# A change to a kernel

A Trainium2 kernel in raw Bass. Each change is traced through the code before it is run; then its result is given, and at the end why.

## The inputs

The reference program's inputs, by name, type and shape:

~~~text
x: float32 [12500, 256]
src: int32 [200000]
dst: int32 [200000]
edge_weight: float32 [200000]
L0_gnn_W: float32 [2, 4, 256, 32]
L0_gnn_b: float32 [2, 4, 32]
L0_gnn_att: float32 [1, 4, 64]
L0_gnn_scale: float32 [2, 4, 32]
L0_gnn_offset: float32 [2, 4, 32]
L1_gnn_W_msg: float32 [512, 256]
L1_gnn_b_msg: float32 [256]
L1_gnn_W_upd: float32 [512, 256]
L1_gnn_b_upd: float32 [256]
L1_gnn_gamma: float32 [256]
L1_gnn_beta: float32 [256]
~~~

## The kernel

This version passes the check below. Parts that the changes do not touch are left out, as marked.

~~~python
import concourse.bass as bass
from concourse import mybir
from contextlib import ExitStack
f32 = mybir.dt.float32
i32 = mybir.dt.int32
bf16 = mybir.dt.bfloat16
ALU = mybir.AluOpType
ACT = mybir.ActivationFunctionType
AX = mybir.AxisListType
N = 12500
E = 200000
NT = 98
NP = 49
# ... lines 14 to 46 left out
U_EDGE = {"u0": 12, "u1": 12}
# ... lines 48 to 50 left out
U_MID = U_X1 + 2
U_FIN = 5 + 2 * U_NORM
FIRSTS = [(2, c0, min(c0 + 4, NC)) for c0 in range(0, NC, 4)]
TABS = [(kind, c0, min(c0 + 4, NC)) for kind in range(2) for c0 in range(0, NC, 4)]
SHARED = {"b_" + n: ("s_" + m, NB) for n, m in (("hs", "oh"), ("me", "pr"), ("mm", "rk"), ("rc", "L"), ("rv", "F"), ("s2", "O"), ("sc", "lb"),
                                                ("sq", "ev"), ("var", "e2"), ("xc", "eq"), ("z", "or"), ("y", "pay"))}
SHARED.update({"d_xt" + g: ("a_xt" + g, 16 * (13 if g == "0" else 12)) for g in "012"})
SHARED.update({"f_" + n: ("d_" + m, NP) for n, m in (("oh", "ar"), ("m", "hs"), ("acc", "me"), ("ag", "xc"), ("qe", "rv"),
                                                     ("ot", "s2"), ("re", "sc"), ("sq", "z"))})
SHARED.update({"g_" + n: ("d_" + m, NP) for n, m in (("re", "re"), ("at", "lk"), ("tr", "u"), ("mm", "mm"), ("sq", "sq"), ("add", "x"),
                                                     ("r1", "rc"), ("v1", "var"), ("h", "as"))})
SHARED.update({"g_gm": ("a_gm", NP)})
SHARED.update({"g_" + n: ("b_" + n, NP) for n in ("rn", "sr", "r2", "v2")})
SHARED.update({"g_" + n: ("b_" + m, 2 * NP) for n, m in (("n1", "nm"), ("b1", "bn"), ("a1", "ag"))})
SHARED.update({f"f_g{g + 4}": (f"e_g{g}", 64 * ((NG - g + 3) // 4)) for g in range(4)})
SHARED.update({"ump": ("u0p", 2 * 1600), "u1p": ("e_d", NG), "ufp": ("tp", 1 + len(TABS)), "umv": ("tb", T_DONE), "u_w": ("u_l", 96)})
def wait(e, sem, v):
    if isinstance(v, int):
        if v > 0:
            e.wait_ge(sem, v)
    else:
        e.wait_ge(sem, v)
def drive(e, total, u, body, head=1, tail=0):
    for j in range(total):
        body(j, j % u, j // u)
def looped(e, total, body, tail=0):
    body(0, 0, 0)
    with e.Fori(1, total - tail) as i:
        body(i, 0, i)
    for j in range(total - tail, total):
        body(j, 0, j)
def owned(g):
    for j in (g // 8 - 1, g // 8):
        if 0 <= j < NP and g - 8 * j < 12:
            yield j, g - 8 * j
LAST_ROW = [33 * (p + 1) + 11 for p in range(NP)]
FIRST_B = [-(-n // 4) + 1 for n in LAST_ROW]
B_STEPS = 22
E_END = FIRST_B[NP - 1] + B_STEPS
# ... lines 90 to 99 stand in the diff
def uses(i, g, d, u):
    return i + ((g - d) // u + 1)
def gate(e, s):
    e.sem_inc(s, 1)
def uses2(i, g, d):
    return i * 2 + ((g - d) // 2 + 1)
def known(j, *conditions):
    return isinstance(j, int) and any(f(j) for f in conditions)
def gnn(nc, x, xT, src, dst, srcB, dstB, ewB, dst0, W0, b0, att, scale, offset, Wm, bm, Wu, bu, gam, bet, cst, out):
    ctx = ExitStack()
    with ctx:
        def sb(name, shape, dt=f32):
            return ctx.enter_context(nc.sbuf_tensor(name, shape, dt))
        sems = {}
        def S(name):
            name = SHARED[name][0] if name in SHARED else name
            if name not in sems:
                sems[name] = ctx.enter_context(nc.semaphore("q_" + name))
            return sems[name]
        def base(name):
            return SHARED[name][1] if name in SHARED else 0
        def waitn(e, name, v):
            if not isinstance(v, int) or v > 0:
                e.wait_ge(S(name), v + base(name))
        def dram(name, shape, dt=f32):
            return nc.dram_tensor(name, shape, dt).ap()
        srcT = dram("d_src", (CROWS, 128), i32)
        dstT = dram("d_dst", (CROWS, 128), i32)
        d_tile = dram("d_tile", (NC, 128), i32)
        d_t = dram("d_t", (NROW, 256))
        d_l = dram("d_l", ((ZROW + 1) * 256,))
        rows_l = d_l.rearrange("(a b) -> a b", b=256)
        runs_l = d_l.rearrange("(a b c) -> a b c", b=CAP, c=2)
        acc0 = dram("d_acc0", (NROW + 128, 256))
        acc1 = dram("d_acc1", (NROW + 128, 256))
        d_xp = dram("d_xp", (NROW, 256))
        d_x1 = dram("d_x1", (NROW, 256))
        d_p = dram("d_p", (NROW, 256))
        d_q = dram("d_q", (NROW, 256))
# ... lines 139 to 169 left out
        def carve(buf, start=0):
            at = [start]
            def take(*shape):
# ... lines 173 to 175 left out
                v = buf[:, at[0]:at[0] + n]
                at[0] += n
                assert at[0] <= buf.shape[1], at[0]
# ... lines 179 to 240 left out
        before = take(100)
        diag = take(100)
        thr, first, rows, part, lower, flag, wide = (take(1) for _ in range(7))
# ... lines 244 to 342 left out
        def stored_p(e):
            e.wait_ge(S("b_s3"), 16 * NP)
        def stored_b(e):
            stored_own(e)
            stored_p(e)
            e.wait_ge(S("b_s1"), 16 * NP)
            e.wait_ge(S("b_s4"), 16 * NP)
# ... lines 350 to 358 left out
        def _(e):
# ... lines 360 to 394 left out
            def loadt(p, buf, j, g):
                waitn(e, p + "_mm", j - 3)
                if known(j, lambda j: j == NP - 1):
# ... lines 398 to 404 left out
            e.wait_ge(s_A, A_TILE)
            e.dma_start(d_tile.rearrange("c p -> p c"), tI, allow_slow_non_contiguous=True).then_inc(s_tl, 16)
            e.wait_ge(s_tl, 16)
            e.dma_start(trow[:, :], d_tile).then_inc(s_tl, 16)
            e.wait_ge(s_A, A_LOC)
            e.dma_start(d_loc.rearrange("(c p) n -> p c n", p=128), gD).then_inc(S("lc"), 16)
            def load(j, g, i):
                if j + 2 < NP:
                    loadt("a", XT0, j + 2, g + 2)
                q = j - 3
                if q >= 0:
                    waitn(e, "a_gm", q + 1)
                    e.dma_start(pair(d_t, q), TS[q % 4]).then_inc(S(f"a_ts{q % 4}"), 16)
            drive(e, NP + 3, 4, load, tail=5)
            e.wait_ge(S("tb"), T_TILE)
            e.wait_ge(s_tl, 32)
            e.dma_start(d_tile.rearrange("c p -> p c"), tIe, allow_slow_non_contiguous=True).then_inc(s_tl, 16)
            e.wait_ge(s_tl, 48)
            e.dma_start(trowE[:, :], d_tile).then_inc(s_tl, 16)
            e.wait_ge(S("tb"), T_DONE)
            def columns(j):
                waitn(e, "d_mm", j - 2)
                n = 256 if j < NP - 1 else 128 + LASTR
                e.dma_start(XT0B[j % 3][:, :, 0:n], xT.rearrange("(k p) n -> p k n", p=128)[:, :, j * 256:j * 256 + n])\
                 .then_inc(S(f"d_xt{j % 3}"), 16)
            columns(0)
            columns(1)
            for g in range(E_END):
                for j, o in owned(g):
                    if o == 0 and j + 2 < NP:
                        columns(j + 2)
                    if o == 5:
                        waitn(e, f"d_st{j % 2}", 16 * (j // 2))
                        if j < NP - 1:
                            e.dma_start(X0[j % 2], pair(x, j)).then_inc(S(f"d_in{j % 2}"), 16)
                        else:
                            e.dma_start(X0[j % 2][:, 0, :], x[j * 256:j * 256 + 128, :]).then_inc(S(f"d_in{j % 2}"), 16)
                            e.dma_start(X0[j % 2][0:LASTR, 1, :], x[j * 256 + 128:N, :]).then_inc(S(f"d_in{j % 2}"), 16)
# ... lines 443 to 449 stand in the diff
                        e.dma_start(X1[p % 2], pair(d_xp, p)).then_inc(S(f"b_in{p % 2}"), 16)
                    if o == 14:
                        waitn(e, "b_xb", p + 1)
                        e.dma_start(pair(d_x1, p), X1[p % 2]).then_inc(S("b_s1"), 16)
                    if o == 17:
                        waitn(e, "b_pq", 3 * p + 1)
                        e.dma_start(pair(d_p, p), PB).then_inc(S("b_s3"), 16)
                    if o == 21:
                        waitn(e, "b_pq", 3 * p + 3)
                        e.dma_start(pair(d_u, p), PB).then_inc(S("b_s4"), 16)
            stored_b(e)
            waitn(e, "b_x", NP)
            e.dma_start(WUB, Wu[256:512, :].rearrange("(k p) n -> p k n", p=128)).then_inc(s_w, 16)
            e.dma_start(GM, gam.rearrange("(a n) -> a n", a=1).to_broadcast([128, 256])).then_inc(s_w, 16)
            e.wait_ge(S("lc"), 16)
            def spread(j):
                waitn(e, "f_ot", j - 2)
                e.dma_start(LBC[j % 3], d_loc[4 * j:4 * j + 4, :].rearrange("(o a) b -> o (a b)", o=1).to_broadcast([128, 512]))\
                 .then_inc(S(f"f_l{j % 3}"), 16)
            spread(0)
            spread(1)
# ... lines 471 to 477 stand in the diff
                    if o == 7:
                        waitn(e, "g_add", p)
                        e.dma_start(XR, pair(d_x1, p)).then_inc(S("g_x"), 16)
                    if o == 17:
                        waitn(e, "g_n2", 2 * (p + 1))
                        if p < NP - 1:
                            e.dma_start(pair(out, p), UH[p % 3]).then_inc(S(f"g_st{p % 3}"), 16)
                        else:
                            e.dma_start(out[p * 256:p * 256 + 128, :], UH[p % 3][:, 0, :]).then_inc(S(f"g_st{p % 3}"), 16)
                            e.dma_start(out[p * 256 + 128:N, :], UH[p % 3][0:LASTR, 1, :]).then_inc(S(f"g_st{p % 3}"), 16)
            finished(e)
        @block.gpsimd
        def _(e):
            e.memset(zer[:, :], 0.0).then_inc(s_pad, 1)
            e.memset(padi, -1).then_inc(s_pad, 1)
            e.memset(ones[:, :], 1.0).then_inc(s_pad, 1)
            e.wait_ge(s_A, A_ROW)
            e.indirect_dma_start(out=row_i[0:NT + 1, :], out_offset=None, in_=dst.rearrange("(p c) -> p c", p=125),
                                 in_offset=bass.IndirectOffsetOnAxis(ap=ri[0:NT + 1, :], axis=0)).then_inc(S("Ar"), 16)
            e.wait_ge(s_tab, 16 * 8)
            e.wait_ge(s_A, A_CHUNK)
            for k, (t, d) in enumerate(((dstF, gD.bitcast(i32)), (srcF, gS.bitcast(i32)))):
                for cc in range(NC):
                    e.indirect_dma_start(out=d[:, cc, :], out_offset=None, in_=t,
                                         in_offset=bass.IndirectOffsetOnAxis(ap=cI[:, cc:cc + 1], axis=1)).then_inc(S(f"Ag{k}"), 16)
            e.wait_ge(s_w, 16 * 13)
            e.wait_ge(S("s_prep"), S_PREP)
            e.wait_ge(S("s_lz"), 32)
            def sort(j, g, i, a):
                h = g % 2
                if not done(j, NB, 3):
                    q = 1 - h
                    ev, tk, rec = EV[q][0:NT], TK[q][0:NT], REC[(g - 3) % 4][0:NT]
                    waitn(e, "s_ev", j - 2)
                    e.tensor_tensor(tk, ev[:, 0:2 * CAP], ev[:, 2 * CAP:4 * CAP], ALU.add).then_inc(S("s_k0"), 1)
                    e.tensor_scalar(offi[(g - 3) % 4][0:NT, :], run[0:NT, :], lim[0:NT, :], None, ALU.min).then_inc(S("s_k1"), 1)
                    e.tensor_scalar(cm[0:NT, :], cm[0:NT, :], ev[:, 5 * CAP:5 * CAP + 1], None, ALU.max).then_inc(S("s_k1"), 1)
                    waitn(e, "s_k1", (j - 3) * 3 + 1)
# ... lines 516 to 545 left out
            waitn(e, "d_x", NP)
# ... lines 547 to 613 left out
        def _(e):
# ... lines 615 to 624 left out
            def sort(j, g, i, a):
# ... lines 626 to 644 left out
                if 0 <= q < NP:
# ... lines 646 to 681 left out
                if o == 7:
                    waitn(e, "d_var", j + 1)
                    e.activation(SD(j), sm(j % 2, 56, 8), ACT.Sqrt).then_inc(S("d_sq"), 1)
            def node(p, o):
                if o == 3:
                    waitn(e, "b_rv", p)
                    waitn(e, "b_xc", p + 1)
                    e.activation(SQ1, XC1, ACT.Square).then_inc(S("b_s2"), 1)
                if o == 5:
                    waitn(e, "b_var", p + 1)
                    e.activation(sb2(p, 64, 8), sb2(p, 56, 8), ACT.Sqrt).then_inc(S("b_sq"), 1)
                if o == 10:
                    waitn(e, "b_v2", p + 1)
                    e.activation(sb2(p, 100, 2), sb2(p, 98, 2), ACT.Sqrt).then_inc(S("b_sr"), 1)
                if o == 12:
                    waitn(e, "b_xb", p)
                    waitn(e, "b_tr", p)
                    waitn(e, "b_rn", p + 1)
                    for b in range(2):
                        e.activation(XN[:, b, :], X1[p % 2][:, b, :], ACT.Identity,
                                     bias=sb2(p, 104 + b, 1), scale=sb2(p, 102 + b, 1)).then_inc(S("b_nm"), 1)
                if o == 14:
                    waitn(e, "b_mm", 3 * p)
                    waitn(e, "b_tr", p + 1)
                    e.activation(XT1, q4(PS[3][:, :]), ACT.Copy).then_inc(S("b_xt"), 1)
                if o == 16:
                    waitn(e, "b_s4", 16 * p)
                    waitn(e, "b_mm", 3 * p + 1)
                    e.activation(PB, q2(PS[3][:, :]), ACT.Copy).then_inc(S("b_pq"), 1)
                if o == 18:
                    waitn(e, "b_mm", 3 * p + 2)
                    e.activation(big[:, 2 * p + 1:2 * p + 3, :], q2(PS[3][:, :]), ACT.Copy).then_inc(S("b_pq"), 1)
                if o == 20:
                    waitn(e, "b_s3", 16 * (p + 1))
                    waitn(e, "b_mm", 3 * p + 3)
                    e.activation(PB, q2(PS[3][:, :]), ACT.Copy).then_inc(S("b_pq"), 1)
            for g in range(E_END):
                if g <= NG:
# ... lines 720 to 726 stand in the diff
                waitn(e, "f_ag", 2 * (j - 3))
                for k in range(4):
                    s = e.activation(OH1[j % 4][:, k, :], iota, ACT.Square, bias=tabN[:, j, k:k + 1])
                s.then_inc(S("f_sq"), 1)
                waitn(e, "f_sq", j + 1)
                e.activation(OH1[j % 4], OH1[j % 4], ACT.Relu, scale=-1.0, bias=1.0).then_inc(S("f_oh"), 1)
            onehot(0)
            def node1(p, o):
                u = UH[p % 3]
                if o == 1:
                    waitn(e, "g_mm", p)
                    waitn(e, "g_tr", p + 1)
                    for b in range(2):
                        a = e.activation(AT[:, 2 * b:2 * b + 2, :], q4(PG[:, :])[:, 2 * b:2 * b + 2, :], ACT.Copy,
                                         scale=has[:, 2 * p + b:2 * p + b + 1])
                    a.then_inc(S("g_at"), 1)
                if o == 4:
                    waitn(e, "g_h", p + 1)
                    e.activation(u, u, ACT.Relu).then_inc(S("g_re"), 1)
                if o == 7:
                    waitn(e, "g_v1", p + 1)
                    e.activation(sm(p, 100, 2), sm(p, 98, 2), ACT.Sqrt).then_inc(S("g_sq"), 1)
                if o == 9:
                    waitn(e, "g_a1", 2 * (p + 1))
                    waitn(e, "g_rn", p + 1)
                    for b in range(2):
                        e.activation(u[:, b, :], u[:, b, :], ACT.Identity,
                                     bias=sm(p, 104 + b, 1), scale=sm(p, 102 + b, 1)).then_inc(S("g_n1"), 1)
                if o == 14:
                    waitn(e, "g_v2", p + 1)
                    e.activation(sm(p, 50, 2), sm(p, 48, 2), ACT.Sqrt).then_inc(S("g_sr"), 1)
                if o == 16:
                    waitn(e, "g_rm", p + 1)
                    for b in range(2):
                        e.activation(u[:, b, :], u[:, b, :], ACT.Identity,
                                     bias=sm(p, 54 + b, 1), scale=sm(p, 52 + b, 1)).then_inc(S("g_n2"), 1)
# ... lines 763 to 773 stand in the diff
            e.wait_ge(s_A, A_M)
            e.matmul(PS[6][0:NT + 1, 0:1], before[0:125, 0:NT + 1], ones[0:125, 0:1], start=True, stop=True).then_inc(s_Ap, 1)
            e.wait_ge(s_const, 16)
            e.wait_ge(s_A, A_CNT)
            e.matmul(PS[7][:, 0:NT + 1], ones[0:NT + 1, :], diag[0:NT + 1, 0:NT + 1], start=True, stop=True)
            e.matmul(PS[7][:, NT + 1:NT + 2], ones[0:125, :], flag[0:125, :], start=True, stop=True).then_inc(s_Ap, 1)
            for n, (kind, c0, c1) in enumerate(TABS + FIRSTS):
                if c0 == 0 and kind < 2:
                    e.wait_ge(s_A, (A_LOC, A_LOC + 1)[kind])
                wait(e, s_At, n - 1)
                for cc in range(c0, c1):
                    v = (gD, gS)[kind][:, cc, :] if kind < 2 else nf[:, cc:cc + 1].to_broadcast([128, 128])
                    m = e.transpose(PS[n % 2][:, (cc - c0) * 128:(cc - c0 + 1) * 128], v, ident)
                m.then_inc(s_Ap, 1)
            e.wait_ge(s_w, 16 * 13)
            e.wait_ge(s_A, A_BIAS)
            def bias(o, n):
                return e.matmul(o, onesb[0:3, :], b3[0:3, n, :], start=False, stop=True)
            def half(o, t, b, c0, n):
                for k in range(2):
                    e.matmul(o, t[:, k, b * 128:(b + 1) * 128], w0[:, k, c0:c0 + 128], start=(k == 0), stop=False)
                return e.matmul(o, onesb[0:3, :], b3[0:3, 0, c0:c0 + 128], start=False, stop=True)
            e.wait_ge(S("s_prep"), S_PREP)
            e.wait_ge(s_At, len(TABS + FIRSTS))
            def sort(j, g, i, a):
                h = g % 2
                if not done(j, NB):
                    waitn(e, "s_lb", j - 1)
                    t = tfp[0:LANES, j * COLS:j * COLS + COLS, 0]
                    b15 = [LANES, COLS, COLS - 1]
                    o = grid(PS[h][:, 256:496], COLS - 1)
                    e.matmul(o, idb[0:LANES, :], t[:, 0:COLS - 1].unsqueeze(1).to_broadcast(b15), start=True, stop=False)
                    e.matmul(o, ngb[0:LANES, :], t.unsqueeze(2).to_broadcast(b15), start=False, stop=False)
                    e.matmul(o, idb[0:LANES, :], msk[0:LANES], start=False, stop=True)
                    waitn(e, "s_oh", j + 1)
                    for k in range(COLS):
                        m = e.matmul(PS[h][:, 0:NT], ltb[0:LANES, :], OHS[g][0:LANES, k * NT:(k + 1) * NT],
                                     start=(k == 0), stop=(k == COLS - 1))
                    m.then_inc(S("s_L"), 1)
# ... lines 813 to 851 left out
                    waitn(e, "d_x", j - 1)
                    waitn(e, f"d_xt{j % 3}", 16 * (j // 3 + 1))
                    for b in range(2):
                        m = half(PS[1 + j % 2][:, b * 128:(b + 1) * 128], XT0B[j % 3], b, 0, 0)
                    m.then_inc(S("d_mm"), 1)
            def node(p, o):
                if o == 13:
                    waitn(e, "b_pq", 3 * p)
                    waitn(e, "b_xt", p)
                    waitn(e, "b_nm", 2 * (p + 1))
                    for b in range(2):
                        for k in range(2):
                            m = e.transpose(PS[3][:, (2 * b + k) * 128:(2 * b + k + 1) * 128], XN[:, b, k * 128:(k + 1) * 128], ident)
                    m.then_inc(S("b_tr"), 1)
                if o in (15, 17, 19):
                    n = (o - 15) // 2
                    waitn(e, "b_xt", p + 1)
                    waitn(e, "b_pq", 3 * p + n)
                    for b in range(2):
                        v = PS[3][:, b * 256:b * 256 + 256]
                        for k in range(2):
                            w = wut[:, k, :] if n == 2 else wm[:, k, n * 256:n * 256 + 256]
                            m = e.matmul(v, XT1[:, 2 * b + k, :], w, start=(k == 0), stop=(n == k == 1))
                        if n != 1:
                            m = bias(v, 1 + n // 2)
                    m.then_inc(S("b_mm"), 1)
            def edge0(j, g, i):
                if not done(j, NG, 1):
                    q = (g - 1) % 2
                    waitn(e, "e_acc", 4 * (j - 2))
                    waitn(e, "e_oh", j)
                    waitn(e, "e_sw", j)
                    for k in range(4):
                        m = e.matmul(PS[4 + 2 * q + k // 2][:, (k % 2) * 256:(k % 2) * 256 + 256],
                                     OH[q][:, k, :], GB[(g - 1) % 4][:, k, :], start=True, stop=True)
                    m.then_inc(S("e_d"), 1)
            for g in range(E_END):
                if g <= NG:
# ... lines 890 to 896 stand in the diff
            def edge1(j):
                if 2 <= j < NG + 2:
                    waitn(e, "f_re", j - 1)
                    waitn(e, "f_oh", j - 1)
                    for h in range(2):
                        H = 2 * (j - 2) + h
                        waitn(e, "f_acc", 2 * (H - 3))
                        for k in range(2):
                            m = e.matmul(turn(H, AB)[:, k * 256:k * 256 + 256], OH1[(j - 2) % 4][:, 2 * h + k, :],
                                         G1[(j - 2) % 8][:, 2 * h + k, :], start=True, stop=True)
                        m.then_inc(S("f_ag"), 1)
                if j < NG:
                    e.load(regs, four(trow, j))
                    ts = [e.snap(r, min_val=0, max_val=NT - 1) for r in regs]
                    waitn(e, "f_ot", j + 1)
                    for h in range(2):
                        H = 2 * j + h
                        waitn(e, "f_m", H - 2)
                        for k in range(2):
                            m = e.matmul(turn(H, QB)[:, k * 256:k * 256 + 256], OT1[j % 2][:, 2 * h + k, :],
                                         big[:, ts[2 * h + k] + 1, :], start=True, stop=True)
                        m.then_inc(S("f_qe"), 1)
            def node1(p, o):
                if o == 0:
                    waitn(e, "g_h", p)
                    waitn(e, "f_acc", min(LAST_ROW[p], 4 * NG))
                    for b in range(2):
                        for k in range(2):
                            m = e.transpose(PG[:, (2 * b + k) * 128:(2 * b + k + 1) * 128], big[:, 2 * p + b, k * 128:(k + 1) * 128], ident)
                    m.then_inc(S("g_tr"), 1)
                if o == 2:
                    waitn(e, "g_at", p + 1)
                    if p == 0:
                        e.wait_ge(s_w, 16 * 15)
                    for b in range(2):
                        for k in range(2):
                            m = e.matmul(PG[:, b * 256:(b + 1) * 256], AT[:, 2 * b + k, :], WUB[:, k, :], start=(k == 0), stop=(k == 1))
# ... lines 934 to 940 stand in the diff
                    def one(j, g, i):
                        waitn(e, name + "v", j * U_EDGE[name] + 1)
                        e.transpose(PS[0][0:LANES, 0:LANES], ukf[0:LANES, :].to_broadcast([LANES, LANES]), ident[0:LANES, 0:LANES])\
                         .then_inc(S(name + "p"), 1)
                        waitn(e, name + "v", j * U_EDGE[name] + U_EDGE[name] - 1)
                        e.matmul(PS[1][0:LANES, 0:256], uE[0:LANES, 0:LANES], uM[0:LANES, :], start=True, stop=True)\
                         .then_inc(S(name + "p"), 1)
                    looped(e, 1600, one)
                edges("u0")
                e.wait_ge(S("u_l"), 96)
                def middle(j, g, i):
                    waitn(e, "umv", j * U_MID + U_X1)
                    for k in range(2):
                        m = e.transpose(PS[2][:, k * 128:(k + 1) * 128], vN[:, k * 128:(k + 1) * 128], ident)
                    m.then_inc(S("ump"), 1)
                    waitn(e, "umv", j * U_MID + U_MID - 1)
                    for k in range(2):
                        e.matmul(PS[3][:, :], vT[:, k * 128:(k + 1) * 128], wm[:, k, :], start=(k == 0), stop=False)
                    bias(PS[3][:, 0:256], 1).then_inc(S("ump"), 1)
                looped(e, NT, middle)
                edges("u1")
                waitn(e, "u_w", 32)
                def final(j, g, i):
                    waitn(e, "u_m", 32 * (NT + 1 + j))
                    for k in range(2):
                        e.transpose(PS[4][:, k * 128:(k + 1) * 128], vX[:, k * 128:(k + 1) * 128], ident)
                    for k in range(2):
                        m = e.transpose(PS[4][:, (2 + k) * 128:(3 + k) * 128], vA[:, k * 128:(k + 1) * 128], ident)
                    m.then_inc(S("ufp"), 1)
                    waitn(e, "ufv", j * U_FIN + 1)
                    for k in range(4):
                        e.matmul(PS[5][:, 0:256], vPQ[:, k * 128:(k + 1) * 128], WU[:, k, :], start=(k == 0), stop=False)
                    bias(PS[5][:, 0:256], 2).then_inc(S("ufp"), 1)
                looped(e, NT, final)
            unsorted(e, "pe_u", slow)
        @block.vector
        def _(e):
            n = [0]
# ... lines 979 to 985 left out
            A1(e.tensor_copy(first[0:125, :], dst_i[0:125, 0:1]))
            A1(e.tensor_scalar(before[0:125, :], c[0:125, C_IO:C_IO + 100], 128.0, first[0:125, :], ALU.mult, ALU.is_gt))
# ... lines 988 to 1102 left out
            def sort(j, g, i, a):
# ... lines 1104 to 1115 left out
                if 0 <= q < NP:
# ... lines 1117 to 1133 left out
                if 0 <= q < NP:
# ... lines 1135 to 1143 left out
                if 0 <= q < NP:
# ... lines 1145 to 1215 left out
            def own(j, o):
# ... lines 1217 to 1244 left out
                if o == 9:
                    waitn(e, f"d_in{j % 2}", 16 * (j // 2 + 1) + (16 if j == NP - 1 else 0))
# ... lines 1247 to 1276 left out
                    e.tensor_reduce(bh(sb2(p, 48, 8)), h4(SQ1), AX.X, ALU.add).then_inc(S("b_rv"), 1)
                    waitn(e, "b_rv", p + 1)
                    e.tensor_scalar(sb2(p, 56, 8), sb2(p, 48, 8), 1.0 / 32, 1e-9, ALU.mult, ALU.add).then_inc(S("b_var"), 1)
                if o == 6:
                    waitn(e, "b_sq", p + 1)
                    e.reciprocal(sb2(p, 72, 8), sb2(p, 64, 8)).then_inc(S("b_rc"), 1)
                    waitn(e, "b_sc", p)
                    waitn(e, "b_rc", p + 1)
                    e.tensor_tensor(h4(Z1), h4(XC1), bh(sb2(p, 72, 8)).unsqueeze(3).to_broadcast(hb), ALU.mult).then_inc(S("b_z"), 1)
                if o == 7:
                    waitn(e, "b_z", p + 1)
                    waitn(e, "b_v", p + 1)
                    e.tensor_tensor(YB, Z1, bc2(scb[:, 128:256]), ALU.mult).then_inc(S("b_sc"), 1)
                x1 = X1[p % 2]
                if o == 8:
                    waitn(e, f"b_in{p % 2}", 16 * (p // 2 + 1))
                    waitn(e, "b_sc", p + 1)
                    e.tensor_tensor(x1[:, :, 128:256], x1[:, :, 128:256], YB, ALU.add).then_inc(S("b_x"), 1)
                    waitn(e, "b_x", p + 1)
                    for b in range(2):
                        e.bn_stats(sb2(p, 80 + 6 * b, 6), x1[:, b, :]).then_inc(S("b_bn"), 1)
                mv = sb2(p, 92, 4).rearrange("p (b t) -> p b t", t=2)
                if o == 9:
                    waitn(e, "b_bn", 2 * (p + 1))
                    for b in range(2):
                        e.bn_aggr(sb2(p, 92 + 2 * b, 2), sb2(p, 80 + 6 * b, 6)).then_inc(S("b_ag"), 1)
                    waitn(e, "b_ag", 2 * (p + 1))
                    e.tensor_scalar(sb2(p, 98, 2), mv[:, :, 1], 1e-5, None, ALU.add).then_inc(S("b_v2"), 1)
                if o == 11:
                    waitn(e, "b_sr", p + 1)
                    e.reciprocal(sb2(p, 102, 2), sb2(p, 100, 2)).then_inc(S("b_r2"), 1)
                    waitn(e, "b_r2", p + 1)
                    e.scalar_tensor_tensor(sb2(p, 104, 2), mv[:, :, 0], -1.0, sb2(p, 102, 2), ALU.mult, ALU.mult).then_inc(S("b_rn"), 1)
                if o == 13:
                    waitn(e, "b_nm", 2 * (p + 1))
                    e.tensor_tensor(x1, XN, bc2(bbt[:, :]), ALU.add).then_inc(S("b_xb"), 1)
            e.wait_ge(S("w2"), 32)
            for g in range(E_END):
                if g <= NG + 1:
# ... lines 1316 to 1322 stand in the diff
            stored_b(e)
            def fits(j):
                waitn(e, f"f_l{j % 3}", 16 * (j // 3 + 1))
                waitn(e, "f_qe", 2 * (j - 1))
                e.tensor_scalar(OT1[j % 2].rearrange("p a b -> p (a b)"), LBC[j % 3], c[:, C_PID:C_PID + 1], None, ALU.is_equal)\
                 .then_inc(S("f_ot"), 1)
            fits(0)
            def tiles(j):
                if not 3 <= j < NG + 3:
                    return None
                e.load(regs, four(trow, j - 3))
                return [e.snap(r, min_val=0, max_val=NT - 1) for r in regs]
            def add(j, ts, k):
                if ts:
                    H = 2 * (j - 3) + k // 2
                    waitn(e, "f_ag", H + 1)
                    waitn(e, "f_acc", (j - 3) * 4 + k)
                    e.scalar_tensor_tensor(big[:, ts[k], :], big[:, ts[k], :], tabK[:, j - 3, k:k + 1],
                                           turn(H, AB)[:, (k % 2) * 256:(k % 2) * 256 + 256],
                                           ALU.mult, ALU.add).then_inc(S("f_acc"), 1)
            def message(j):
                if j < NG:
                    waitn(e, f"f_g{j % 8}", 64 * (j // 8 + 1))
                    for h in range(2):
                        waitn(e, "f_qe", 2 * j + h + 1)
                        v = G1[j % 8][:, 2 * h:2 * h + 2, :]
                        e.tensor_tensor(v, v, q2(turn(2 * j + h, QB)[:, :]), ALU.add).then_inc(S("f_m"), 1)
            def node1(p, o):
                u = UH[p % 3]
                if o == 3:
                    waitn(e, f"g_in{p % 3}", 16 * (p // 3 + 1))
                    waitn(e, "g_mm", p + 1)
                    e.tensor_tensor(u, u, q2(PG[:, :]), ALU.add).then_inc(S("g_h"), 1)
                if o in (5, 12):
                    waitn(e, "g_re" if o == 5 else "g_add", p + 1)
                    for b in range(2):
                        e.bn_stats(sm(p, 80 + 6 * b if o == 5 else 6 * b, 6), u[:, b, :]).then_inc(S("g_b1" if o == 5 else "g_b2"), 1)
                if o in (6, 13):
                    at, frm, to, n = (92, 80, 98, "1") if o == 6 else (12, 0, 48, "2")
                    waitn(e, "g_b" + n, 2 * (p + 1))
                    for b in range(2):
                        e.bn_aggr(sm(p, at + 2 * b, 2), sm(p, frm + 6 * b, 6)).then_inc(S("g_a" + n), 1)
                    waitn(e, "g_a" + n, 2 * (p + 1))
                    e.tensor_scalar(sm(p, to, 2), sm(p, at, 4).rearrange("p (b t) -> p b t", t=2)[:, :, 1], 1e-5, None,
                                    ALU.add).then_inc(S("g_v" + n), 1)
                if o in (8, 15):
                    at, sq, rc, rn, names = (92, 100, 102, 104, ("g_sq", "g_r1", "g_rn")) if o == 8 else (12, 50, 52, 54, ("g_sr", "g_r2", "g_rm"))
                    waitn(e, names[0], p + 1)
                    e.reciprocal(sm(p, rc, 2), sm(p, sq, 2)).then_inc(S(names[1]), 1)
                    waitn(e, names[1], p + 1)
                    e.scalar_tensor_tensor(sm(p, rn, 2), sm(p, at, 4).rearrange("p (b t) -> p b t", t=2)[:, :, 0], -1.0,
                                           sm(p, rc, 2), ALU.mult, ALU.mult).then_inc(S(names[2]), 1)
                if o == 10:
                    if p == 0:
                        e.wait_ge(s_w, 16 * 15)
                    waitn(e, "g_n1", 2 * (p + 1))
                    e.tensor_tensor(u, u, bc2(GM), ALU.mult).then_inc(S("g_gm"), 1)
                if o == 11:
                    e.wait_ge(S("g_x"), 16 * (p + 1))
                    waitn(e, "g_gm", p + 1)
                    e.tensor_tensor(u, u, XR, ALU.add).then_inc(S("g_add"), 1)
            for g in range(F_END):
                ts = tiles(g)
                add(g, ts, 0)
# ... lines 1387 to 1397 stand in the diff
                message(g)
            def slow():
                e.wait_ge(S("u_l"), 96)
                def counted(name, j, per):
                    at = [0]
                    def U(ins):
                        at[0] += 1
                        ins.then_inc(S(name), 1)
                        waitn(e, name, j * per + at[0])
                        go(e)
                    return U, at
                def rsqrt(U, v, y, t):
                    U(e.tensor_scalar(t.bitcast(i32), v.bitcast(i32), 1, None, ALU.arith_shift_right))
                    U(e.tensor_scalar(y.bitcast(i32), t.bitcast(i32), -1.0, 1597463007.0, ALU.mult, ALU.add))
                    for _ in range(4):
                        U(e.tensor_tensor(t, y, y, ALU.mult))
                        U(e.tensor_tensor(t, t, v, ALU.mult))
                        U(e.tensor_scalar(t, t, -0.5, 1.5, ALU.mult, ALU.add))
                        U(e.tensor_tensor(y, y, t, ALU.mult))
                def norm(U, buf, to, n, eps):
                    w = 256 // n
                    b = [128, n, w]
                    def heads(v):
                        return v[:, 0:256].rearrange("p (h d) -> p h d", h=n)
                    def wide(v):
                        return v[:, 0:n].unsqueeze(2).to_broadcast(b)
                    U(e.tensor_reduce(v1[:, 0:n], heads(buf), AX.X, ALU.add))
                    U(e.tensor_scalar(v1[:, 0:n], v1[:, 0:n], 1.0 / w, None, ALU.mult))
                    U(e.tensor_tensor(heads(vC), heads(buf), wide(v1), ALU.subtract))
                    U(e.tensor_tensor(vS, vC, vC, ALU.mult))
                    U(e.tensor_reduce(v2[:, 0:n], heads(vS), AX.X, ALU.add))
                    U(e.tensor_scalar(v3[:, 0:n], v2[:, 0:n], 1.0 / w, eps, ALU.mult, ALU.add))
                    rsqrt(U, v3[:, 0:n], v4[:, 0:n], v5[:, 0:n])
                    U(e.tensor_tensor(heads(to), heads(vC), wide(v4), ALU.mult))
                def edges(name, key, other):
                    def one(j, g, i):
                        U, at = counted(name + "v", j, U_EDGE[name])
                        waitn(e, name + "s", 16 * j)
# ... lines 1436 to 1441 left out
                        assert at[0] == U_KEYS[name]
# ... lines 1443 to 1460 left out
                        assert at[0] == U_EDGE[name], at
                    looped(e, 1600, one)
                edges("u0", uS, uD)
                def middle(j, g, i):
                    U, at = counted("umv", j, U_MID)
# ... lines 1466 to 1484 left out
                    assert at[0] == U_X1, at
# ... lines 1486 to 1491 left out
                    assert at[0] == U_MID, at
                looped(e, NT, middle)
                edges("u1", uD, uS)
                def final(j, g, i):
                    U, at = counted("ufv", j, U_FIN)
# ... lines 1497 to 1507 left out
                    assert at[0] == U_FIN, at
# ... lines 1509 to 1524 left out
def kernel(**inputs):
# ... lines 1526 to 1535 left out
    for name in _INS:
        a = _np.ascontiguousarray(laid[name] if name in laid else inputs[name])
        arrays[f"in_{name}_dram"] = a
        args.append(nc.dram_tensor(f"in_{name}_dram", a.shape, _mybir.dt.from_np(a.dtype), kind="ExternalInput").ap())
    a = constants()
    arrays["in_cst_dram"] = a
    args.append(nc.dram_tensor("in_cst_dram", a.shape, _mybir.dt.from_np(a.dtype), kind="ExternalInput").ap())
    args.append(nc.dram_tensor("out_0_dram", (N, 256), f32, kind="ExternalOutput").ap())
# ... lines 1544 to 1546 left out
~~~

## The check

Each version is built for the chip and then run in the instruction-level simulator with its race detector on. The run must end, and the outputs must be finite and agree with the reference within bounds. A version can fail by a data race, a semaphore race, a deadlock, NaN or inf, wrong values, a read of memory that it has not written, or a refusal by the build. The simulator fills memory that was never written with NaN and refuses most reads of bytes that still belong to an earlier tile. The race detector takes semaphore waits and drains, with what follows from them, as order. Queue order serves between TensorE's matmuls and transposes, except in the row-tile case below; on another engine it does not order a compute instruction's write after an earlier compute instruction's read, whatever the distance. It also counts as data races, when nothing orders them, two engines on one PSUM bank and 32-partition quadrant, reads included; two matmuls from different row tiles of one tiling mode into one bank and quadrant; and two Pool instructions in which different Q7 cores both read or both write the same 16 partitions, the cores being counted from each operand's start partition. A wait on an engine's compute instruction covers its earlier compute instructions. Most reads of SBUF or PSUM bytes last written under another tensor's name are refused, padding included.

## Change 1, to the kernel above

~~~diff
--- before.py
+++ after.py
@@ -90,10 +90,18 @@
 FIRST_F = [-(-n // 4) + 3 for n in LAST_ROW]
 F_STEPS = 18
 F_END = FIRST_F[NP - 1] + F_STEPS
-def dense(g, first, steps):
+def placed(first, steps, hurry):
+    at = {}
     for p in range(NP):
-        if 0 <= g - first[p] < steps:
-            yield p, g - first[p]
+        start, per = hurry.get(p, (steps, 1))
+        for o in range(steps):
+            g = first[p] + (o if o < start else start + (o - start) // per)
+            at.setdefault(g, []).append((p, o))
+    return at
+AT_B = placed(FIRST_B, B_STEPS, {NP - 5: (14, 2), NP - 4: (8, 2), NP - 3: (0, 2), NP - 2: (0, 3)})
+AT_F = placed(FIRST_F, F_STEPS, {NP - 4: (8, 2), NP - 3: (0, 2), NP - 2: (0, 3)})
+def dense(g, at):
+    return at.get(g, ())
 def sorting(e, body):
     for j in range(NB + 3):
         body(j, j % 4, j // 4, j < NP)
@@ -443,7 +451,7 @@
                     if o == 11:
                         waitn(e, "d_x", j + 1)
                         e.dma_start(pair(d_xp, j), X0[j % 2]).then_inc(S(f"d_st{j % 2}"), 16)
-                for p, o in dense(g, FIRST_B, B_STEPS):
+                for p, o in dense(g, AT_B):
                     if o == 0:
                         waitn(e, f"d_st{p % 2}", 16 * (p // 2 + 1))
                         waitn(e, "b_s1", 16 * (p - 1))
@@ -471,7 +479,7 @@
             for g in range(F_END):
                 if g + 2 < NG:
                     spread(g + 2)
-                for p, o in dense(g, FIRST_F, F_STEPS):
+                for p, o in dense(g, AT_F):
                     if o == 0:
                         waitn(e, f"g_st{p % 3}", 16 * (p // 3))
                         e.dma_start(UH[p % 3], pair(d_u, p)).then_inc(S(f"g_in{p % 3}"), 16)
@@ -720,7 +728,7 @@
                     edge0(g, g % 4, g // 4)
                 for j, o in owned(g):
                     own(j, o)
-                for p, o in dense(g, FIRST_B, B_STEPS):
+                for p, o in dense(g, AT_B):
                     node(p, o)
             stored_b(e)
             def onehot(j):
@@ -763,11 +771,11 @@
             for g in range(F_END):
                 if g + 1 < NG:
                     onehot(g + 1)
+                for p, o in dense(g, AT_F):
+                    node1(p, o)
                 if g < NG:
                     waitn(e, "f_m", 2 * (g + 1))
                     e.activation(G1[g % 8], G1[g % 8], ACT.Relu).then_inc(S("f_re"), 1)
-                for p, o in dense(g, FIRST_F, F_STEPS):
-                    node1(p, o)
         @block.tensor
         def _(e):
             e.wait_ge(s_pad, 3)
@@ -890,7 +898,7 @@
                     edge0(g, g % 4, g // 4)
                 for j, o in owned(g):
                     own(j, o)
-                for p, o in dense(g, FIRST_B, B_STEPS):
+                for p, o in dense(g, AT_B):
                     node(p, o)
             waitn(e, "b_pq", 3 * NP)
             regs = [e.alloc_register(f"pet{k}") for k in range(4)]
@@ -934,7 +942,7 @@
                     m.then_inc(S("g_mm"), 1)
             for g in range(F_END):
                 edge1(g)
-                for p, o in dense(g, FIRST_F, F_STEPS):
+                for p, o in dense(g, AT_F):
                     node1(p, o)
             def slow():
                 def edges(name):
@@ -1316,7 +1324,7 @@
                     edge0(g, g % 4, g // 4)
                 for j, o in owned(g):
                     own(j, o)
-                for p, o in dense(g, FIRST_B, B_STEPS):
+                for p, o in dense(g, AT_B):
                     node(p, o)
             e.wait_ge(S("e_acc"), 4 * NG)
             waitn(e, "b_pq", 3 * NP)
@@ -1387,11 +1395,11 @@
                 if g + 1 < NG:
                     fits(g + 1)
                 add(g, ts, 1)
-                for p, o in dense(g, FIRST_F, F_STEPS):
+                for p, o in dense(g, AT_F):
                     if p % 2 == 0:
                         node1(p, o)
                 add(g, ts, 2)
-                for p, o in dense(g, FIRST_F, F_STEPS):
+                for p, o in dense(g, AT_F):
                     if p % 2 == 1:
                         node1(p, o)
                 add(g, ts, 3)
~~~

### Trace

1. The hunks, in the diff's order.
 - `dense(g, first, steps)` becomes a lookup in tables `AT_B` and `AT_F`, built by `placed`. The entries of `hurry` put several steps of one `p` on one `g`.
 - Sync, first part: `AT_B` drives buffers X1 and PB and semaphores `b_in`, `b_s1`, `b_s3`, `b_s4`.
 - Sync, second part: `AT_F` drives UH, XR, `g_in`, `g_x`, `g_st`.
 - ScalarE: `AT_B` drives `node` (XN, XT1, PB, big). `AT_F` drives `node1`, which now precedes the Relu on `G1[g % 8]` with its `f_m` wait.
 - TensorE: `AT_B` drives PS[3]. `AT_F` drives PG.
 - VectorE: `AT_B` drives X1 and the small columns. `AT_F` keeps even `p` after `add(g, ts, 1)` and odd `p` after `add(g, ts, 2)`.
 - No shape, bank or operand changes.

2. The tables in numbers, with NP = 49. `LAST_ROW` is 1496, 1529, 1562, 1595, 1628 for p = 44 to 48. `FIRST_B` is therefore 375, 384, 392, 400, 408.
 - p = 44 with (14, 2): o 0 to 13 on g 375 to 388, then pairs, with 20 and 21 on 392.
 - p = 45 with (8, 2): o 0 to 7 on 384 to 391, 8 and 9 on 392, 14 and 15 on 395, 20 and 21 on 398.
 - p = 46 with (0, 2): 0 and 1 on 392, 12 and 13 on 398, 14 and 15 on 399, 20 and 21 on 402.
 - p = 47 with (0, 3): 0 to 2 on 400, 12 to 14 on 404, 21 on 407.
 - p = 48 keeps one step per g: 408 to 429. `E_END` = 430 still holds.
 - For early p the placement matches the old one, for example p = 0 from g = 12 and p = 20 from 177.

3. Does a step now wait on a step placed later, giving deadlock in the B part? In each g the list has p ascending and o ascending, alike on all engines. The tight case is PS[3]: `waitn(e, "b_pq", 3 * p)` at o = 13 needs o = 20 of p − 1. For p = 46 both fall on g = 398, but (45, 20) stands before (46, 13). For p = 47 it is 404 against 402, for p = 45 it is 394 against 392, and for p = 44 it is 388 against 387. Two steps of one p on one g, such as o = 14 after o = 13, stay in list order on every engine. These waits all look backward.

4. Does the F part deadlock, with VectorE's even-first order? `FIRST_F` is 386, 394, 402, 410 for p = 45 to 48. On g = 394 VectorE handles p = 46 (o 0, 1: no VectorE work) before (45, 8). On 395, (46, 3) waits for `g_mm`, which needs ScalarE (46, 1) on 394. That stands behind ScalarE (45, 9), which needs VectorE (45, 8) on 394, already earlier in VectorE's queue. On 398, (46, 8) needs ScalarE (46, 7) on 397, behind (45, 14), which needs VectorE (45, 13) on 396. The chain closes each time.

5. Does moving `node1` before the Relu block anything? ScalarE on g waits on VectorE and TensorE steps of g or earlier. VectorE's `message(g)` comes after its nodes of g, whose inputs from ScalarE lie on earlier g or on p = 45 and later, past the edge groups. TensorE's `waitn(e, "f_re", j - 1)` needs the Relu of group g − 2 only. The move leaves the order of the Relu on G1 against its consumers to `f_m` and `f_re`, both kept.

6. F buffers: `UH[p % 3]` for p = 47 waits `g_st2` for 240, the store of p = 44, and the next store on that semaphore is p = 47's own. XR is guarded by `g_add` and `g_x`, one load at a time. These semaphores never have a later increment in flight at a wait.

7. Semaphores of the B stores next. `b_s3` is raised at o = 17 and waited at o = 20 of the same p for 16 * (p + 1). The next raise, o = 17 of p + 1, needs `b_pq` 3 * p + 4, which comes after that ScalarE wait. `b_s4` is raised at o = 21, after the p-th ScalarE o = 20, and waited for 16 * p at o = 16. Both keep a single DMA outstanding.

8. `b_s1` is different. At o = 0 Sync has `waitn(e, "b_s1", 16 * (p - 1))`, before loading `X1[p % 2]`. At o = 14 it issues `e.dma_start(pair(d_x1, p), X1[p % 2]).then_inc(S("b_s1"), 16)`. Does the store of p − 1 precede the wait of p in Sync's queue?
 - Old placement: o = 0 of p falls on o = 8 or 9 of p − 1, before its o = 14. Only stores up to p − 2 have been issued, so 16 * (p − 1) means all of them.
 - New, p = 45: the wait is on 384, the store of 44 on 389. Unchanged.
 - New, p = 46: the wait is on 392, the store of 45 on 395. Unchanged.
 - New, p = 47: the wait for 16 * 46 = 736 is on 400, but the store of 46 is on 399. Stores 45 and 46 have both been issued.
 - New, p = 48: the wait for 752 is on 408, but the store of 47 is on 404. Again one too many.

9. Does something else hold the store of 46 until the store of 45 has landed? Sync's own wait before it is `waitn(e, "b_xb", p + 1)`. `b_xb` comes from VectorE at (46, 13), which waits `b_nm`; that comes from ScalarE (46, 12), which waits `b_xb` 46, `b_tr` 46 and `b_rn` 47. The X1[0] of p = 46 was loaded after `b_s1` reached 16 * 45, which covers the store of 44 only. `b_s3` and `b_s4` count other DMAs. No printed wait covers the store of 45.

10. The consequence. The Trainium skill's DMA page states that a DMA raises its semaphore by 16 as up to 16 engines finish independently, and that with two DMAs in flight on one semaphore the wait can pass before the first has fully landed. Here 736 can be reached by part of store 45 plus part of store 46. The load of p = 47 then overwrites X1[1] while store 45 may still be reading it. Such a wait is one that different increments can meet.

11. One more suspicion: ScalarE (p, 18) writes `big[:, 2 * p + 1:2 * p + 3, :]`, and 47 now does so on 406, before 48 starts on 408. Whether slot 96 still holds sums for node 48 depends on VectorE and edge lines left out, so it stays open.

12. Weighing. The order and deadlock checks close. The wait on `b_s1` for p = 47 and 48 is met by increments of two unordered stores, on every schedule in the sense of the detector. The X1 overwrite is its consequence, and step 11 is only possible. The forecast is a semaphore race.

Verdict before the run: it fails with a semaphore race (chance of passing: 7 in 100).

### Result

The version passed the check. It also gave the right result on a Trainium2 chip.

## Why change 1 passed

A near version deadlocked:

~~~text
DeadlockException: Deadlock detected!
simulate(): machine quiescent with 27 timeline(s) still parked — deadlock:
  core 0 I-107018: parked on SemWait { wait: SyncWait { sync_type: semaphore, id: 200, ant_name: Some("q_d_re"), wait_mode: sem_ge_imm, wait_value: Some(96), wait_reg: None }, receive_overhead_ns: 7 }
  core 0 I-14297: parked on SemWait { wait: SyncWait { sync_type: semaphore, id: 173, ant_name: Some("q_d_xc"), wait_mode: sem_ge_imm, wait_value: Some(841), wait_reg: None }, receive_overhead_ns: 8 }
[cut]
~~~

From that version to this one:

~~~diff
--- before.py
+++ after.py
@@ -772,9 +772,9 @@
                 if g + 1 < NG:
                     onehot(g + 1)
+                for p, o in dense(g, AT_F):
+                    node1(p, o)
                 if g < NG:
                     waitn(e, "f_m", 2 * (g + 1))
                     e.activation(G1[g % 8], G1[g % 8], ACT.Relu).then_inc(S("f_re"), 1)
-                for p, o in dense(g, AT_F):
-                    node1(p, o)
         @block.tensor
         def _(e):
~~~

The first place to break is g = 396 of the second part. `NP - 3: (0, 2)` puts steps 4 and 5 of p = 46 together there (394 + 2). VectorE's step 5 waits for `g_re` 47, which ScalarE raises in step 4 of the same g. `message(396)`, which raises `f_m` to 794, stands behind that wait on VectorE. So ScalarE must do step 4 before it waits `f_m` 794 for the Relu. The moved loop `for p, o in dense(g, AT_F): node1(p, o)` ensures this: step 4 needs only `g_h` 47, from VectorE's step 3 on 395.

The near version kept the loop after the Relu and closed the cycle. Its message has `q_d_re` at 96, which is base 49 plus 47: VectorE's step 5 of p = 46. `q_d_xc` at 841 is `f_ag` 792. TensorE can raise only 791, since H = 791 needs `f_acc` 1576 and VectorE has reached 1574. That waiter is likely a Pool gather, in lines left out.

The rule is the code's: a wait must not stand in a queue before the step that its producer needs.

The trace in hindsight. Step 9 went wrong: "`b_s3` and `b_s4` count other DMAs". It assumed that such a count says nothing about `b_s1`. ScalarE's step (45, 20) waits `b_s3` for 16 * 46 on g = 398, listed before (46, 12) there. (46, 12) feeds `b_nm`, then `b_xb` 47, which Sync awaits before store 46. Sync issues d_p store 45 (396) after d_x1 store 45 (395). The Trainium skill's DMA page says an increment lands only after every earlier write from its SDMA engine, across queues. If both stores use the same engines, as 128 partitions each suggest, store 45 has landed before store 46 starts. Likewise (46, 20) on 402 precedes (47, 12) on 404. So steps 8, 10 and 12 named no fault; how the detector credits this is not shown.

Step 5 closed the real risk with a false reason: VectorE's inputs "lie on earlier g or on p = 45 and later, past the edge groups". Step 5 of p = 46 takes its input from 396 itself, and the near version's deadlock shows the edge groups were not past.

To carry over. When several pipeline steps are packed into one loop trip, check each pair now sharing a trip against the waits between them in every engine's queue. Before calling a shared DMA semaphore ambiguous, follow waits on later DMAs of the same queue, with the engines they use.
